# A change to a kernel

A Trainium2 kernel in raw Bass. Each change is traced through the code before it is run; then its result is given, and at the end why.

## The inputs

From the reference program:

~~~python
kernel_name = 'mk_prb_d1_jaxref_r8_7a434a'
_drawn_inputs = setup_inputs
def setup_inputs(seed: int=0):
    np.random.seed(seed)
    _w = jnp.asarray
    def _L0_attn_setup():
        import jax, jax.numpy as jnp
        import numpy as np
        B, N, D = (8, 128, 512)
        H = 8
        HEAD_DIM = D // H
        E = HEAD_DIM // H
        key = jax.random.key(seed)
        ks = jax.random.split(key, 7)
        s = 0.02
        return {'x': jax.random.normal(ks[0], (B, N, D), dtype=jnp.float32), 'Wqk_w': jax.random.normal(ks[1], (2 * HEAD_DIM, D), dtype=jnp.float32) * s, 'Wqk_b': jnp.zeros((2 * HEAD_DIM,), dtype=jnp.float32), 'Wv_w': jax.random.normal(ks[2], (HEAD_DIM, D), dtype=jnp.float32) * s, 'Wv_b': jnp.zeros((HEAD_DIM,), dtype=jnp.float32), 'Wo_w': jax.random.normal(ks[3], (D, HEAD_DIM), dtype=jnp.float32) * s, 'Wo_b': jnp.zeros((D,), dtype=jnp.float32)}
    _L0_attn_in = _L0_attn_setup()
    def _L0_ffn_setup():
        import jax, jax.numpy as jnp
        import numpy as np
        TOP_K = 2
        key = jax.random.key(seed)
        k0, k1, k2 = jax.random.split(key, 3)
        B, S, D, H, E = (4, 256, 512, 512, 8)
        sc = 1.0 / np.sqrt(D).astype(np.float32)
        x = jax.random.normal(k0, (B, S, D), dtype=jnp.float32)
        W_gate = jax.random.normal(k1, (D, E), dtype=jnp.float32) * sc
        b_gate = jnp.zeros((E,), dtype=jnp.float32)
        W_e = jax.random.normal(k2, (E, D, H), dtype=jnp.float32) * sc
        b_e = jnp.zeros((E, H), dtype=jnp.float32)
        return {'x': x, 'W_gate': W_gate, 'b_gate': b_gate, 'W_e': W_e, 'b_e': b_e}
    _L0_ffn_in = _L0_ffn_setup()
    _d = {'L0_attn_x': _L0_attn_in['x'], 'L0_attn_Wqk_w': _L0_attn_in['Wqk_w'], 'L0_attn_Wqk_b': _L0_attn_in['Wqk_b'], 'L0_attn_Wv_w': _L0_attn_in['Wv_w'], 'L0_attn_Wv_b': _L0_attn_in['Wv_b'], 'L0_attn_Wo_w': _L0_attn_in['Wo_w'], 'L0_attn_Wo_b': _L0_attn_in['Wo_b'], 'L0_ffn_W_gate': _L0_ffn_in['W_gate'], 'L0_ffn_b_gate': _L0_ffn_in['b_gate'], 'L0_ffn_W_e': _L0_ffn_in['W_e'], 'L0_ffn_b_e': _L0_ffn_in['b_e']}
    _x0 = _d['L0_attn_x']
    _d['L0_attn_x'] = jax.random.normal(jax.random.fold_in(jax.random.key(seed), 1), (4, 512, 512), dtype=_x0.dtype)
    del _x0
    return _d
def setup_inputs(seed=0):
    import zlib
    import numpy as np
    out = dict(_drawn_inputs(seed))
    spreads = {'L0_attn_Wqk_b': (0.0, 0.8),
     'L0_attn_Wv_b': (0.0, 0.8),
     'L0_attn_Wo_b': (0.0, 0.1),
     'L0_ffn_b_gate': (0.0, 0.1),
     'L0_ffn_b_e': (0.0, 0.1)}
    factors = {'L0_attn_Wqk_w': 8.0, 'L0_attn_Wv_w': 8.0, 'L0_attn_Wo_w': 8.0}
    for name, (base, spread) in spreads.items():
        noise = np.random.default_rng([zlib.crc32(name.encode()), seed]).standard_normal(out[name].shape)
        drawn = base * np.exp(spread * noise) if base else spread * noise
        out[name] = jnp.asarray(drawn.astype(out[name].dtype))
    for name, factor in factors.items():
        out[name] = (out[name] * factor).astype(out[name].dtype)
    return out
~~~

## The kernel

This version passes the check below. Parts that the changes do not touch are left out, as marked.

~~~python
from contextlib import ExitStack
import concourse.bass as bass
from concourse import mybir
F32 = mybir.dt.float32
F32R = mybir.dt.float32r
BF16 = mybir.dt.bfloat16
I32 = mybir.dt.int32
U32 = mybir.dt.uint32
ALU = mybir.AluOpType
ACT = mybir.ActivationFunctionType
AX = mybir.AxisListType
P = 128
B, N, D = 4, 512, 512
T = B * N
NT = T // P
KC = D // P
H, HE = 8, 8
HD = H * HE
G = 2
HG = H // G
NE, F = 8, 512
QT = N // P
NS = (2 * T + NE * (P - 1)) // P
NSE = NS + NS % 2
NC = 2 * NT
EPS = 1e-5
BY_128 = 1.5 * 2.0 ** 30
VC = HE + 1
V0 = 2 * HD
GC = V0 + H * VC
PW = GC + NE
RI = 6
RW = 5
RING = 3
GROUPS = ((0, 2), (2, 4), (4, 6), (6, 8), (8, 12), (12, 16))
RX = 14
XF = 10
LATE = 4
NW = 2 * LATE
SCALES_AT = {2: 4, 4: 5}
SPLIT_STEP = dict(zip((2, 4, 6, 8, 10, 11, 12, 13), range(NW)))
W_STEP = {step - 3: c for step, c in SPLIT_STEP.items() if c >= 1}
LATE_STEP = {12: (LATE,), 13: (LATE + 1,), 15: (LATE + 2, LATE + 3)}
LATE_USES = [len(range(k, NW, RW)) for k in range(NE - LATE)]
AFTER = NE - 1
K_LAY, Q_LAY = (0, 1, 1, 1), (0, 2, 0, 2)
FREE_0, FREE_1 = NT, 2 * NT
SCORES_AT = 5, 21
FIRST_UNIT_AT = NS - 2
assert SCORES_AT[0] + H * QT // 2 <= SCORES_AT[1] and SCORES_AT[1] + H * QT // 2 <= FIRST_UNIT_AT
FIRST_HALF, HALVES = 2, 48
def attention_and_experts(nc, x, wqk, bqk, wv, bv, wo, bo, wg, bg, we, be, out):
    x_rows = x.rearrange("b n d -> (b n) d")
    out_rows = out.rearrange("b n d -> (b n) d")
    xn_dram = nc.dram_tensor("xn_rows", (T, D), F32).ap()
    y_dram = nc.dram_tensor("expert_rows", (NS * P, F), F32).ap()
    ctx = ExitStack()
    with ctx:
        def sb(name, shape, dt, where=ctx):
            return where.enter_context(nc.sbuf_tensor(name, shape, dt))
        def sem(name):
            return ctx.enter_context(nc.semaphore(name))
        ident = sb("ident", [P, P], F32)
        before = sb("before", [P, P], BF16)
# ... lines 65 to 70 left out
        wo_hi = sb("wo_hi", [P, D], F32R)
        wo_lo = sb("wo_lo", [P, D], F32R)
        proj = sb("proj", [P, NT, PW], F32)
# ... lines 74 to 122 left out
        res = sb("res", [P, 4, D], F32)
        o_sum = sb("o_sum", [P, 2, N], F32)
# ... lines 125 to 134 left out
        probs = sb("probs", [P, 2, HG, N], F32)
        k_t3 = sb("k_t3", [P, G, N], F32R)
        q_t3 = sb("q_t3", [P, G, N], F32R)
        o_t = sb("o_t", [P, N], F32R)
        acc = sb("acc", [P, NT, D], F32)
# ... lines 140 to 142 left out
        ps_l = ctx.enter_context(nc.psum_tensor("ps_l", [P, 4, 512], F32))
        ps_r = ctx.enter_context(nc.psum_tensor("ps_r", [P, RING, 512], F32))
        ps_o = ctx.enter_context(nc.psum_tensor("ps_o", [P, 512], F32))
        ps_y, ps_t = ps_l[:, 0:2, :], ps_l[:, 2:4, :]
# ... lines 147 to 192 left out
        misc_filled = sem("misc_filled")
# ... lines 194 to 198 left out
        exp_done = sem("exp_done")
        pv_done = sem("pv_done")
        o_kept = sem("o_kept")
        o_laid = sem("o_laid")
        acc_in = [sem(f"acc_in{i}") for i in range(NT)]
        ya_in = [sem(f"ya_in{i}") for i in range(NT)]
        yb_in = [sem(f"yb_in{i}") for i in range(NT)]
        y_relu = sem("y_relu")
        half_bias = sem("half_bias")
        res_made = sem("res_made")
        res_out = [sem(f"res_out{s}") for s in range(4)]
        def unit_jobs(b, u):
            plan = {(0, 2): [("max", 1, 1)], (0, 3): [("k", 3, 0)], (0, 4): [("k", 3, 1)], (0, 5): [("q", 3, 0)], (0, 7): [("q", 3, 1)],
                    (1, 0): [("max", 2, 0)], (2, 0): [("max", 2, 1)], (2, 5): [("max", 3, 0)], (3, 2): [("max", 3, 1)]}.get((b, u), [])
            last = {2: [("o", b - 1, 1)], 3: [("turn", b - 1, 0)], 4: [("out", b - 1, 0)], 5: [("out", b - 1, 1)],
                    6: [("out", b - 1, 2)], 7: [("out", b - 1, 3)]}.get(u, [])
            return plan + (last if b >= 1 else []) + ([("o", b, 0)] if u == 6 else [])
        def tile_jobs(n):
            return {14: [("max", 0, 0)], 18: [("k", 1, 0), ("k", 1, 1)],
                    20: [("q", 1, 0), ("q", 1, 1)], 22: [("max", 0, 1)], 30: [("max", 1, 0)], 32: [("k", 2, 0), ("k", 2, 1)],
                    34: [("q", 2, 0), ("q", 2, 1)], FIRST_UNIT_AT: [("first", 0, j) for j in range(HG)]}.get(n, [])
        def batch_scores(b, first, count):
            return [("score", b, HG * (a // (HG * QT)) + a % HG, a // HG % QT) for a in range(first, first + count)]
        def tile_scores(n):
            for b in range(2):
                k = n - SCORES_AT[b]
                if 0 <= k < H * QT // 2 and k % 2 == 0:
                    return batch_scores(b, 2 * k, HG)
            return []
        def tile_maxima(n):
            for b in range(2):
                k = n - SCORES_AT[b]
                if 0 <= k < H * QT // 2:
                    return batch_scores(b, 2 * k, 2)
            return []
        def spread_scores():
            halves = [[] for t in range(2 * 2 * HG * B)]
            left = [("score", b, g * HG + j, i) for b in range(2, B) for g in range(G) for i in range(QT) for j in range(HG)]
            for k in range(HALVES):
                t = FIRST_HALF + k
                for n in range(2 * H * QT * k // HALVES, 2 * H * QT * (k + 1) // HALVES):
                    taken = [item[2] % HG for item in halves[t]] + [2 * (t % 2), 2 * (t % 2) + 1]
                    item = [item for item in left if item[2] % HG not in taken][0]
                    left.remove(item)
                    halves[t].append(item)
            return halves
        half_scores = spread_scores()
        TAIL = ("o", 0), ("o", 1), ("turn", 0), ("out", 0), ("out", 1), ("turn", 1), ("out", 2), ("out", 3)
        ring = [("k", 0, 0), ("k", 0, 1), ("q", 0, 0), ("q", 0, 1)]
        for n in range(NS):
            ring += tile_scores(n) + tile_jobs(n)
        for b in range(B):
            for u in range(2 * HG):
                t = 2 * (2 * HG * b + u)
                ring += half_scores[t] + unit_jobs(b, u) + half_scores[t + 1]
        in_tiles = 4 + sum(len(tile_scores(n) + tile_jobs(n)) for n in range(NS))
        in_bank = {item: n % (RING + 1) if n < in_tiles else (n - in_tiles) % RING for n, item in enumerate(ring)}
        user_before = {item: [other for other in ring[:n] if in_bank[other] == in_bank[item]][-1:] for n, item in enumerate(ring)}
        KEPT = ("k", "q", "max", "turn", "first")
        score_no = {item: n for n, item in enumerate(item for item in ring if item[0] == "score")}
        misc_no = {item: n for n, item in enumerate(item for item in ring if item[0] != "score")}
        act_no = {item: n for n, item in enumerate(item for item in ring if item[0] in KEPT)}
        dve_no = {item: n for n, item in enumerate(item for item in ring if item[0] not in KEPT)}
        group_scores = {(b, g): [item for item in ring if item[0] == "score" and item[1] == b and item[2] // HG == g] for b in range(B) for g in range(G)}
        def ring_bank(item):
            return ps_r[:, in_bank[item], :] if in_bank[item] < RING else ps_o[:]
        def wait_kept(eng, item):
            if item[0] in KEPT:
                eng.wait_ge(freed_by_act, act_no[item] + 1)
            else:
                eng.wait_ge(freed_by_dve, dve_no[item] + 1)
        def wait_bank(eng, item):
            for other in user_before[item]:
                wait_kept(eng, other)
        def wait_filled(eng, job):
            eng.wait_ge(misc_filled, misc_no[job] + 1)
        def wait_tail(eng, kind, part):
            eng.wait_ge(misc_filled, len(misc_no) + TAIL.index((kind, part)) + 1)
        def logit_pair(half):
            return (ps_t, ps_y)[half]
        def tail_bank(i):
            return (ps_l[:, 2, :], ps_l[:, 3, :], ps_r[:, 2, :], ps_o[:])[i]
        def v_columns(ap):
            return ap[:, :, V0:GC].rearrange("p c (h e) -> p c h e", e=VC)
        ramp_ps, lower_ps = ps_t[:, 0, 0:P], ps_t[:, 0, P:P + NE * NE].rearrange("p (e f) -> p e f", e=NE)
        place = ps_t[:, 0, 2 * P:2 * P + NT * NE].rearrange("p (i e) -> p i e", e=NE)
        slot_f = ps_t[:, 0, 3 * P:3 * P + NC].rearrange("p (r i) -> p r i", r=2)
        assert P + NE * NE <= 2 * P and NT * NE <= P and (NT - 2) % 2 == 0
        slot_t = ps_t[:, 0, 3 * P + NC:3 * P + 2 * NC].rearrange("p (r i) -> p r i", r=2)
        wp_ps = ps_r[:, 0:2, :].rearrange("p a (c n) -> p (a c) n", c=2)[:, :, 0:3 * HD]
        def x_buf(i):
            at = i % RX
            if at < RI:
                return row_in[:, at, :]
            return w_split[:, NE - 1, (at - RI) // KC, (at - RI) % KC, :].bitcast(F32)
        def x_landed(eng, i):
            eng.wait_ge(x_in[i % RX], 16 * (i // RX + 1))
        def weight_buf(n):
            return w_split[:, NE - 2, 0, n, :].bitcast(F32)
        def norm_group(i):
            return [first <= i < end for first, end in GROUPS].index(True)
        def lay_out(eng, step, steps, b, which):
            s, first, hi_at, lo_at, laid = ((0, 0.0, (2, 10), 18, q_laid[b]) if which == "q" else
                                            (1, 1.0, (2, 18), 10, k_laid[b]))
            exact = proj[:, QT * b:QT * (b + 1), 0:2 * HD].rearrange("p i (h e s) -> p i h e s", e=HE, s=2)[:, :, :, :, s]
            heads = lay[(Q_LAY if which == "q" else K_LAY)[b]][:].rearrange("p i (h c) -> p i h c", c=32)
            for at in hi_at:
                eng.tensor_copy(heads[:, :, :, at:at + HE].bitcast(F32R), exact).then_inc(step, 1)
            eng.memset(heads[:, :, :, 0:2], first).then_inc(step, 1)
            steps[0] += 3
            eng.wait_ge(step, steps[0])
            eng.tensor_tensor(heads[:, :, :, lo_at:lo_at + HE], exact, heads[:, :, :, hi_at[0]:hi_at[0] + HE],
                              ALU.subtract).then_inc(laid, 1)
        block = ctx.enter_context(nc.Block())
        @block.sync
        def _(sp):
            def load_x(i):
                if i >= RX:
                    sp.wait_ge(xn_made, i - RX + 1)
                sp.dma_start(x_buf(i), x_rows[i * P:(i + 1) * P, :]).then_inc(x_in[i % RX], 16)
            def load_w(c):
                if c >= RW:
                    sp.wait_ge(w_hi_made, c - RW + 1)
                e, half = divmod(c, 2)
                src = we[e].rearrange("(c p) h -> p c h", p=P)[:, 2 * half:2 * half + 2, :]
                sp.dma_start(w_split[:, e, 1, 2 * half:2 * half + 2, :].bitcast(F32), src).then_inc(w_in[c % RW], 16)
            def load_late(e):
                sp.wait_ge(w_hi_made, RW * (LATE_USES[e - LATE] - 1) + e - LATE + 1)
                if e == NE - 1:
                    sp.wait_ge(xn_made, RX)
                sp.dma_start(w_split[:, e, 1, :, :].bitcast(F32), we[e].rearrange("(c p) h -> p c h", p=P)).then_inc(w_in[e - LATE], 16)
            for i in range(XF - 2):
                load_x(i)
            load_w(0)
            for i in range(XF - 2, XF):
                load_x(i)
            for i in range(NT):
                sp.wait_ge(xn_made, i + 1)
                sp.dma_start(xn_dram[i * P:(i + 1) * P, :], row_mid[:, i % 4, :]).then_inc(xn_out[i % 4], 16)
                if i + XF < NT:
                    load_x(i + XF)
                if i in W_STEP:
                    load_w(W_STEP[i])
                for e in LATE_STEP.get(i, ()):
                    load_late(e)
            sp.wait_ge(projected, NT)
            sp.wait_ge(proj_kept, NT)
            sp.wait_ge(w_lo_made, NW)
            sp.wait_ge(w_hi_made, NW)
            sp.dma_start(bias_e[:], be.rearrange("(a e) h -> a e h", a=1).to_broadcast([P, NE, F])).then_inc(bias_e_in, 16)
            for n in range(NS):
                sp.wait_ge(y_done, n + 1)
                sp.dma_start(y_dram[n * P:(n + 1) * P, :], row_mid[:, n % 4, :]).then_inc(y_out[n % 4], 16)
            def load_acc(i):
                sp.dma_start(acc[:, i, :], x_rows[i * P:(i + 1) * P, :]).then_inc(acc_in[i], 16)
            def store(i):
                if i < NT - QT:
                    wait_kept(sp, ("out", i // QT, i % QT))
                else:
                    sp.wait_ge(res_made, i - (NT - QT) + 1)
                sp.dma_start(out_rows[i * P:(i + 1) * P, :], res[:, i % 4, :]).then_inc(res_out[i % 4], 16)
            sp.wait_ge(y_made, NS)
            for i in range(NT):
                load_acc(i)
            for i in range(NT):
                store(i)
            for s in range(4):
                sp.wait_ge(res_out[s], 16 * NT // 4)
        @block.gpsimd
        def _(pool):
            steps = [0]
            def link(ins):
                steps[0] += 1
                ins.then_inc(pool_step, 1)
                pool.wait_ge(pool_step, steps[0])
# ... lines 374 to 387 left out
            def root(g):
                ts = slice(*GROUPS[g])
                pool.wait_ge(var_ready, g + 1)
                link(pool.tensor_scalar(small[:, 0, ts], mv[:, ts, 1], EPS, None, ALU.add))
                pool.tensor_tensor(small[:, 2, ts], small[:, 0, ts], small[:, 4, ts], ALU.pow).then_inc(root_ready, 1)
            def pool_scales(g):
                ts = slice(*GROUPS[g])
                mean, d, r, a, s = mv[:, ts, 0], small[:, 0, ts], small[:, 2, ts], small[:, 1, ts], small[:, 3, ts]
                pool.wait_ge(var_ready, g + 1)
                link(pool.tensor_scalar(d, mv[:, ts, 1], EPS, None, ALU.add))
                link(pool.tensor_tensor(r, d, small[:, 4, ts], ALU.pow))
                link(pool.tensor_tensor(a, r, d, ALU.mult))
                link(pool.tensor_tensor(d, a, r, ALU.mult))
                link(pool.tensor_scalar(a, d, 0.5, -1.5, ALU.mult, ALU.add))
                link(pool.tensor_tensor(s, a, r, ALU.mult))
                pool.tensor_tensor(small[:, 6, ts], mean, s, ALU.mult).then_inc(norm_ready, 1)
                pool.tensor_scalar(small[:, 5, ts], s, -1.0, None, ALU.mult).then_inc(norm_ready, 1)
            def low_half(c):
                e, half = divmod(c, 2)
                pool.wait_ge(w_in[c % RW], 16 * (c // RW + 1))
                pool.wait_ge(w_hi_made, c + 1)
                cs = slice(2 * half, 2 * half + 2)
                pool.tensor_tensor(w_split[:, e, 1, cs, :], w_split[:, e, 1, cs, :].bitcast(F32), w_split[:, e, 0, cs, :].bitcast(F32),
                                   ALU.subtract).then_inc(w_lo_made, 1)
# ... lines 412 to 440 left out
            def gather(n):
                if n >= RI:
                    pool.wait_ge(rows_turned, n - RI + 1)
                pool.indirect_dma_start(row_in[:, n % RI, :], None, xn_dram,
                                        bass.IndirectOffsetOnAxis(ap=gather_i[:, n:n + 1], axis=0)).then_inc(rows_in[n % RI], 16)
# ... lines 446 to 475 left out
            def add_rows(i, r, before_it, landed):
                pool.wait_ge(before_it[i], 16)
                pool.indirect_dma_start(acc[:, i, :], None, y_dram,
                                        bass.IndirectOffsetOnAxis(ap=slots_i[:, r, i:i + 1], axis=0),
                                        compute_op=ALU.add).then_inc(landed[i], 16)
# ... lines 481 to 486 left out
        def _(act):
            def row(ap):
                return ap.rearrange("(a d) -> a d", a=1).to_broadcast([P, ap.shape[0]])
# ... lines 490 to 502 left out
            def split_w(c):
                e, half = divmod(c, 2)
                if c < NW:
                    act.wait_ge(w_in[c % RW], 16 * (c // RW + 1))
                else:
                    act.wait_ge(w_in[e - LATE], 16 * (LATE_USES[e - LATE] + 1))
                act.activation(w_split[:, e, 0, 2 * half:2 * half + 2, :], w_split[:, e, 1, 2 * half:2 * half + 2, :].bitcast(F32),
                               ACT.Copy).then_inc(w_hi_made, 1)
            def hi(i):
                act.wait_ge(turned, i + 1)
                if i >= 2:
                    act.wait_ge(projected, i - 1)
                act.activation(t_hi[:, i % 2, :], ps_t[:, i % 2, :], ACT.Copy).then_inc(hi_made, 1)
# ... lines 516 to 540 left out
            act.activation(ramp_ps, ramp[:], ACT.Copy).then_inc(ramp_ready, 1)
            act.activation(lower_ps, lower[:], ACT.Copy).then_inc(ramp_ready, 1)
            for c in range(NW, NW + 4):
                split_w(c)
            act.wait_ge(tiles_hot, 1)
            tiles = hot_tile[:].rearrange("p (r i) n -> p r i n", r=2)
            for i in range(NT):
# ... lines 548 to 550 left out
                act.activation(hot_val[:, g % 3].rearrange("p (r k) n -> p r k n", r=2)[:, :, k, :], tiles[:, :, i, :],
                               ACT.Copy, scale=token_f[:, i:i + 1]).then_inc(values_hot, 1)
            for c in range(NW + 4, NW + 6):
                split_w(c)
            def rows_high(n):
                act.wait_ge(rows_turned, n + 1)
                if n >= 2:
                    act.wait_ge(y_made, n - 1)
                act.activation(t_hi[:, n % 2, :], ps_t[:, n % 2, :], ACT.Copy).then_inc(rows_hi, 1)
            def relu(n):
                act.wait_ge(y_biased, n + 1)
                act.activation(row_mid[:, n % 4, :], row_mid[:, n % 4, :], ACT.Relu, scale=0.5).then_inc(y_relu, 1)
            def keep(kind, b, g):
                job = (kind, b, g)
                wait_filled(act, job)
                if kind == "first":
                    act.wait_ge(y_made, FREE_1)
                    act.activation(probs[:, 0, g, :], ring_bank(job), ACT.Exp).then_inc(freed_by_act, 1)
                    return
                if kind == "k":
                    if b == 2:
                        act.wait_ge(y_made, FREE_1)
                    dst = k_t[b][:, g, :]
                elif kind in ("q", "max"):
                    dst = q_t[b][:, g, :]
                else:
                    if b >= 1:
                        wait_filled(act, ("out", b - 1, QT - 1))
                    dst = o_t[:]
                act.activation(dst, ring_bank(job), ACT.Copy).then_inc(freed_by_act, 1)
            def exponentials(n, half):
                act.wait_ge(logits_ready, 2 * n + half - 1)
                if n == 1:
                    act.wait_ge(y_made, NS)
                if half == 0 and n >= 2:
                    act.wait_ge(pv_done, n - 1)
                act.activation(probs[:, n % 2, 2 * half:2 * half + 2, :], logit_pair(half), ACT.Exp).then_inc(exp_done, 1)
            for job in ring[0:4]:
                keep(*job)
            for n in range(NS + 1):
                if n < NS:
                    rows_high(n)
                if n == 1:
                    for c in range(NW + 6, 2 * NE):
                        split_w(c)
                if n == NS:
# ... lines 597 to 604 left out
            def keep_o(b, g):
                act.wait_ge(pv_done, 2 * HG * b + HG * (g + 1))
                if 2 * b + g >= 2:
                    wait_filled(act, ("o", b - 1, g))
                act.activation(o_sum[:, g, :], ps_o[:], ACT.Copy).then_inc(o_kept, 1)
            for b in range(B):
                for u in range(2 * HG):
# ... lines 612 to 614 left out
                            exponentials(n, half)
                        if half == 0:
                            for job in unit_jobs(b, u):
                                if job[0] in KEPT:
                                    keep(*job)
                    if u == 0 and b >= 1:
                        keep_o(b - 1, 1)
                    if u == HG:
                        keep_o(b, 0)
            halves = [slice(N // 2 * part, N // 2 * (part + 1)) for part in range(2)]
            act.wait_ge(pv_done, 2 * HG * B)
            wait_filled(act, ("o", B - 2, 1))
            for part in range(2):
                act.activation(o_sum[:, 1, halves[part]], ps_o[:, halves[part]], ACT.Copy).then_inc(o_kept, 1)
            wait_filled(act, ("out", B - 2, QT - 1))
            for part in range(2):
                wait_tail(act, "turn", part)
                act.activation(o_t[:, halves[part]], ps_y[:, part, halves[part]], ACT.Copy).then_inc(o_kept, 1)
        @block.vector
        def _(dve):
            steps = [0]
            def link(ins):
                steps[0] += 1
                ins.then_inc(dve_step, 1)
                dve.wait_ge(dve_step, steps[0])
            def moments(i):
                x_landed(dve, i)
                link(dve.bn_stats(stats[:, i % 4, :], x_buf(i)))
                dve.bn_aggr(mv[:, i, :], stats[:, i % 4, :]).then_inc(dve_step, 1)
                steps[0] += 1
            def variance(g):
                ts = slice(*GROUPS[g])
                dve.wait_ge(dve_step, steps[0])
                dve.tensor_scalar(ps_o[:, ts], mv[:, ts, 1], EPS, None, ALU.add).then_inc(var_ready, 1)
            ENDS = {end - 1 for first, end in GROUPS[2:]}
            def later_moments(i):
                x_landed(dve, i)
                link(dve.bn_stats(stats[:, i % 4, :], x_buf(i)))
                dve.bn_aggr(mv[:, i, :], stats[:, i % 4, :]).then_inc(var_ready if i in ENDS else dve_step, 1)
                steps[0] += i not in ENDS
            def scales(g):
                ts = slice(*GROUPS[g])
                r, mean = small[:, 2, ts], mv[:, ts, 0]
                d, a, c, s = (ps_o[:, k * NT:(k + 1) * NT][:, ts] for k in range(4))
                dve.wait_ge(var_ready, g + 1)
                dve.wait_ge(root_ready, g + 1)
                link(dve.scalar_tensor_tensor(out=a, in0=r, scalar=-0.5, in1=d, op0=ALU.mult, op1=ALU.mult))
                link(dve.scalar_tensor_tensor(out=c, in0=r, scalar=1.0, in1=a, op0=ALU.mult, op1=ALU.mult))
                link(dve.scalar_tensor_tensor(out=s, in0=c, scalar=1.5, in1=r, op0=ALU.add, op1=ALU.mult))
                dve.scalar_tensor_tensor(out=small[:, 6, ts], in0=mean, scalar=-1.0, in1=s,
                                         op0=ALU.mult, op1=ALU.mult).then_inc(norm_ready, 1)
                dve.tensor_copy(small[:, 5, ts], s).then_inc(norm_ready, 1)
            def low(i):
                dve.wait_ge(hi_made, i + 1)
                if i >= 2:
                    dve.wait_ge(projected, i - 1)
                dve.tensor_tensor(t_lo[:, i % 2, :], ps_t[:, i % 2, :], t_hi[:, i % 2, :].bitcast(F32),
                                  ALU.subtract).then_inc(lo_made, 1)
            def keep_proj(i):
                dve.wait_ge(projected, i + 1)
                if i == 0:
                    dve.wait_ge(biases_in, 48)
                    dve.wait_ge(sums_ready, 4)
                dve.tensor_tensor(proj[:, i, :], ps_y[:, i % 2, 0:PW], bias_p[:], ALU.add).then_inc(proj_kept, 1)
            def top(i):
                dve.wait_ge(proj_kept, i + 1)
                logits = proj[:, i, GC:PW]
                link(dve.max(top_v[:, i, :], logits))
                dve.max_index(top_i[:, i, :], top_v[:, i, :], logits).then_inc(dve_step, 1)
                steps[0] += 1
# ... lines 685 to 716 left out
            def choose(first, end, chosen):
                ts = slice(first, end)
                dve.wait_ge(dve_step, steps[0])
                link(dve.tensor_copy(top_f[:, :, ts], top_i[:, ts, 0:2].rearrange("p i r -> p r i")))
                link(dve.tensor_tensor(pick[:, :, ts], ramp[:, 0:NE].unsqueeze(1).unsqueeze(1).to_broadcast([P, 2, end - first, NE]),
                                       top_f[:, :, ts].unsqueeze(3).to_broadcast([P, 2, end - first, NE]), ALU.is_equal))
                dve.tensor_tensor(chosen, pick[:, 0, ts], pick[:, 1, ts], ALU.add).then_inc(mask_ready, 1)
# ... lines 724 to 762 left out
            def late_low(c):
                e, half = divmod(c, 2)
                dve.wait_ge(w_in[e - LATE], 16 * (LATE_USES[e - LATE] + 1))
                dve.wait_ge(w_hi_made, c + 1)
                cs = slice(2 * half, 2 * half + 2)
                dve.tensor_tensor(w_split[:, e, 1, cs, :], w_split[:, e, 1, cs, :].bitcast(F32), w_split[:, e, 0, cs, :].bitcast(F32),
                                  ALU.subtract).then_inc(w_lo_made, 1)
            dve.wait_ge(w_lo_made, NW)
            late_low(NW)
            def rows_low(n):
                dve.wait_ge(rows_hi, n + 1)
                dve.tensor_tensor(t_lo[:, n % 2, :], ps_t[:, n % 2, :], t_hi[:, n % 2, :].bitcast(F32),
                                  ALU.subtract).then_inc(rows_lo, 1)
            dve.wait_ge(experts_known, 1)
            dve.wait_ge(bias_e_in, 16)
            def maximum(item):
                kind, b, h, i = item
                dve.wait_ge(scores_ready, score_no[item] + 1)
                if b >= 2 and item == group_scores[b, 0][0]:
                    dve.wait_ge(max_laid, 2 * (b - 1))
                dve.tensor_reduce(row_max[:, b % 2, h, i:i + 1], ring_bank(item), AX.X, ALU.max).then_inc(freed_by_dve, 1)
            def lay_max(b, g):
                wait_kept(dve, group_scores[b, g][-1])
                dve.wait_ge(q_laid[b], 1)
                mx = row_max[:, b % 2, HG * g:HG * (g + 1), :].rearrange("p h i -> p i h")
                heads = lay[Q_LAY[b]][:].rearrange("p i (h c) -> p i h c", c=32)[:, :, HG * g:HG * (g + 1), :]
                link(dve.tensor_scalar(heads[:, :, :, 0].bitcast(F32R), mx, -1.0, None, ALU.mult))
                dve.scalar_tensor_tensor(out=heads[:, :, :, 1], in0=mx, scalar=-1.0, in1=heads[:, :, :, 0],
                                         op0=ALU.mult, op1=ALU.subtract).then_inc(max_laid, 1)
# ... lines 792 to 809 left out
            def lay_o(b, g):
# ... lines 811 to 821 left out
                dve.tensor_tensor(o_tok[:, :, HD + g * HG * HE:HD + (g + 1) * HG * HE], o_exact[:, :, cs],
                                  o_tok[:, :, cs], ALU.subtract).then_inc(o_laid, 1)
            def result(b, i):
                n = QT * b + i
                job = ("out", b, i)
                dve.wait_ge(yb_in[n], 16)
                if n >= 4:
                    dve.wait_ge(res_out[n % 4], 16 * (n // 4))
                wait_filled(dve, job)
                dve.tensor_tensor(res[:, n % 4, :], ring_bank(job), acc[:, n, :], ALU.add).then_inc(freed_by_dve, 1)
            def serve(jobs):
                for kind, b, g in jobs:
                    if kind == "o":
                        lay_o(b, g)
                    elif kind == "out":
                        result(b, g)
# ... lines 838 to 846 left out
            def lay_half(piece):
                wait_tail(dve, "o", piece)
                tiles = range(QT // 2 * piece, QT // 2 * (piece + 1))
                ts = slice(tiles[0], tiles[-1] + 1)
                cs = slice(HG * HE, 2 * HG * HE)
                sums = ps_r[:, piece, :].rearrange("p (i j c) -> p i j c", j=HG, c=32)
                exact = o_exact[:, :, cs].rearrange("p i (j e) -> p i j e", e=HE)
                link(dve.reciprocal(o_inv[:, ts], sums[:, ts, :, HE]))
                link(dve.tensor_tensor(exact[:, ts], sums[:, ts, :, 0:HE], o_inv[:, ts].unsqueeze(3).to_broadcast([P, QT // 2, HG, HE]), ALU.mult))
                link(dve.tensor_copy(o_tok[:, ts, cs].bitcast(F32R), o_exact[:, ts, cs]))
                dve.tensor_tensor(o_tok[:, ts, HD + HG * HE:HD + 2 * HG * HE], o_exact[:, ts, cs], o_tok[:, ts, cs],
                                  ALU.subtract).then_inc(o_laid, 1)
            for piece in range(2):
                lay_half(piece)
            for i in range(QT):
                n = QT * (B - 1) + i
                dve.wait_ge(yb_in[n], 16)
                dve.wait_ge(res_out[n % 4], 16 * (n // 4))
                wait_tail(dve, "out", i)
                dve.tensor_tensor(res[:, n % 4, :], tail_bank(i), acc[:, n, :], ALU.add).then_inc(res_made, 1)
        @block.tensor
        def _(pe):
            def unread_ones(count):
                for _ in range(count):
                    pe.matmul(ps_r[:, 2, :], ones[:], ones[:].unsqueeze(1).to_broadcast([P, KC, P]), start=True, stop=True)
# ... lines 872 to 874 left out
            for c in range(KC):
                pe.transpose(ps_r[:, c // 2, (c % 2) * 256:(c % 2) * 256 + P], weight_buf(0)[:, c * P:(c + 1) * P], ident[:])
                mm = pe.transpose(ps_r[:, c // 2, (c % 2) * 256 + P:(c % 2) * 256 + P + HD], weight_buf(1)[0:HD, c * P:(c + 1) * P],
                                  ident[0:HD, 0:HD])
            mm.then_inc(weights_turned, 1)
            unread_ones(2)
            def turn(i):
                pe.wait_ge(xn_made, i + 1)
                if i >= 2:
                    pe.wait_ge(lo_made, i - 1)
                for c in range(KC):
                    mm = pe.transpose(ps_t[:, i % 2, c * P:(c + 1) * P], row_mid[:, i % 4, c * P:(c + 1) * P], ident[:])
                mm.then_inc(turned, 1)
            def project(i):
                pe.wait_ge(hi_made, i + 1)
# ... lines 890 to 896 left out
                for c in range(KC):
                    ks = slice(c * P, (c + 1) * P)
                    for a, w in ((t_hi, wp_hi), (t_hi, wp_lo), (t_lo, wp_hi)):
                        mm = pe.matmul(ps_y[:, i % 2, 0:PW], a[:, i % 2, ks], w[:, c, :], start=(n == 0), stop=(n == 3 * KC - 1))
                        n += 1
                mm.then_inc(projected, 1)
            for i in range(NT):
                turn(i)
# ... lines 905 to 913 left out
            def fill(kind, b, g):
                job = (kind, b, g)
                wait_bank(pe, job)
                bank = ring_bank(job)
                if kind in ("k", "q", "max"):
                    if kind == "k":
                        pe.wait_ge(k_laid[b], 1)
                    elif kind == "q":
                        pe.wait_ge(q_laid[b], 1)
                    else:
                        pe.wait_ge(max_laid, 2 * b + g + 1)
                    src = lay[(K_LAY if kind == "k" else Q_LAY)[b]]
                    for i in range(QT):
                        mm = pe.transpose(bank[:, i * P:(i + 1) * P], src[:, i, g * P:(g + 1) * P], ident[:])
                elif kind == "o":
                    pe.wait_ge(o_kept, 2 * b + g + 1)
                    for i in range(QT):
                        mm = pe.transpose(bank[:, i * P:(i + 1) * P], o_sum[:, g, i * P:(i + 1) * P], ident[:])
                elif kind == "turn":
                    pe.wait_ge(o_laid, 2 * b + 2)
                    for i in range(QT):
                        mm = pe.transpose(bank[:, i * P:(i + 1) * P], o_tok[:, i, :], ident[:])
                else:
                    wait_kept(pe, ("turn", b, 0))
                    ts = slice(g * P, (g + 1) * P)
                    pe.matmul(bank, o_t[:, ts], wo_hi[:], start=True, stop=False)
                    mm = pe.matmul(bank, o_t[:, ts], wo_lo[:], start=False, stop=True)
                mm.then_inc(misc_filled, 1)
            def scores(item):
                kind, b, h, i = item
                g, rows = h // HG, slice(32 * (h % HG), 32 * (h % HG) + 32)
                if item == group_scores[b, g][0]:
                    wait_kept(pe, ("k", b, g))
                    wait_kept(pe, ("q", b, g))
                wait_bank(pe, item)
                pe.matmul(ring_bank(item), q_t[b][rows, g, i * P:(i + 1) * P], k_t[b][rows, g, :], start=True, stop=True).then_inc(scores_ready, 1)
            def first_logits(job):
                rows = slice(32 * job[2], 32 * job[2] + 32)
                wait_kept(pe, ("max", 0, 0))
                wait_bank(pe, job)
                pe.matmul(ring_bank(job), k_t[0][rows, 0, 0:P], q_t[0][rows, 0, :], start=True, stop=True).then_inc(misc_filled, 1)
            def logits(b, u, half):
                g, kt = divmod(u, QT)
                n = 2 * HG * b + u
                if n >= 2:
                    pe.wait_ge(exp_done, 2 * n + half - 3)
                elif half == 1:
                    pe.wait_ge(y_biased, NS)
                else:
                    pe.wait_ge(rows_lo, NS)
                if kt == 0 and half == 0:
                    wait_kept(pe, ("max", b, g))
                for k in range(2):
                    j = 2 * half + k
                    rows = slice(32 * j, 32 * j + 32)
                    mm = pe.matmul(logit_pair(half)[:, k, :], k_t[b][rows, g, kt * P:(kt + 1) * P], q_t[b][rows, g, :], start=True, stop=True)
                mm.then_inc(logits_ready, 1)
            def values(b, u):
                g, kt = divmod(u, QT)
                n = 2 * HG * b + u
                if n == 0:
                    wait_kept(pe, ("first", 0, HG - 1))
                else:
                    pe.wait_ge(exp_done, 2 * n)
                if n == 0:
                    wait_kept(pe, [item for item in ring if in_bank[item] == RING][-1])
                elif kt == 0:
                    pe.wait_ge(o_kept, 2 * b + g)
                for j in range(HG):
                    mm = pe.matmul(ps_o[32 * j:32 * j + VC, :], proj[:, QT * b + kt, V0 + (g * HG + j) * VC:V0 + (g * HG + j + 1) * VC], probs[:, n % 2, j, :],
                                   start=(kt == 0), stop=(kt == QT - 1))
                mm.then_inc(pv_done, 1)
            def unread(count, columns=D):
                for _ in range(count):
                    pe.matmul(ps_t[:, 1, 0:columns], wo_hi[:, 0:P], wo_hi[:, 0:columns], start=True, stop=True)
            unread(2)
            pe.wait_ge(mask_ready, 2)
            counts = ps_y[:, 0, 0:(NT + 1) * NE].rearrange("p (i e) -> p i e", e=NE)
            last = NT - 1
            pe.matmul(counts[:, :, :], before[:], mask[:, :, :], start=True, stop=False)
            for i in range(last):
# ... lines 995 to 999 left out
            mm = pe.matmul(counts[:, NT, :], ones[:], mask_last[:, 0, :], start=False, stop=True)
            mm.then_inc(counted, 1)
            unread(12)
            for job in ring[0:2]:
                fill(*job)
            unread(4)
            for c in range(NC):
# ... lines 1007 to 1011 left out
                if c % 4 == 3 and c < NC - 1:
                    mm.then_inc(hot_used, 1)
                    unread(1 if c // 4 < 4 else 0, D // 2)
            mm.then_inc(tokens_found, 1)
            for job in ring[2:4]:
                fill(*job)
            unread(10)
            def turn_rows(n):
                pe.wait_ge(rows_in[n % RI], 16 * (n // RI + 1))
                if n >= 2:
                    pe.wait_ge(rows_lo, n - 1)
                for c in range(KC):
                    mm = pe.transpose(ps_t[:, n % 2, c * P:(c + 1) * P], row_in[:, n % RI, c * P:(c + 1) * P], ident[:])
                mm.then_inc(rows_turned, 1)
            pe.wait_ge(experts_known, 1)
            turn_rows(0)
            for n in range(NS):
# ... lines 1029 to 1040 left out
                for c in range(KC):
                    ks = slice(c * P, (c + 1) * P)
                    for a, w in ((t_hi, 0), (t_hi, 1), (t_lo, 0)):
                        rhs = w_split[:, 0:last + 1, w, c, :][:, bass.ds(e, 1), :].rearrange("p a h -> p (a h)")
                        mm = pe.matmul(ps_y[:, n % 2, :], a[:, n % 2, ks], rhs, start=(k == 0), stop=(k == 3 * KC - 1))
                        k += 1
                mm.then_inc(y_made, 1)
                for item in tile_scores(n):
                    scores(item)
# ... lines 1050 to 1054 left out
            for b in range(B):
                for u in range(2 * HG):
                    n = 2 * HG * b + u
                    if n == 0:
                        continue
                    logits(b, u, 0)
                    for item in half_scores[2 * n]:
                        scores(item)
                    if n == 1:
                        values(0, 0)
                    for job in unit_jobs(b, u):
                        fill(*job)
                    logits(b, u, 1)
                    for item in half_scores[2 * n + 1]:
                        scores(item)
                    if n >= 2:
                        values(*divmod(n - 1, 2 * HG))
            values(B - 1, 2 * HG - 1)
            for kind, part in TAIL:
                if kind == "o":
                    pe.wait_ge(o_kept, 2 * B + part)
                    pe.wait_ge(freed_by_act, len(act_no))
                    pe.wait_ge(freed_by_dve, len(dve_no))
                    for i in range(QT // 2 * part, QT // 2 * (part + 1)):
                        mm = pe.transpose(ps_r[:, part, i * P:(i + 1) * P], o_sum[:, 1, i * P:(i + 1) * P], ident[:])
                elif kind == "turn":
                    pe.wait_ge(o_laid, 2 * B + part)
                    for i in range(QT // 2 * part, QT // 2 * (part + 1)):
                        mm = pe.transpose(ps_y[:, part, i * P:(i + 1) * P], o_tok[:, i, :], ident[:])
                else:
                    pe.wait_ge(o_kept, 2 * B + 2 + part // 2)
                    ts = slice(part * P, (part + 1) * P)
                    pe.matmul(tail_bank(part), o_t[:, ts], wo_hi[:], start=True, stop=False)
                    mm = pe.matmul(tail_bank(part), o_t[:, ts], wo_lo[:], start=False, stop=True)
                mm.then_inc(misc_filled, 1)
_INS = ['L0_attn_x', 'L0_attn_Wqk_w', 'L0_attn_Wqk_b', 'L0_attn_Wv_w', 'L0_attn_Wv_b', 'L0_attn_Wo_w', 'L0_attn_Wo_b',
        'L0_ffn_W_gate', 'L0_ffn_b_gate', 'L0_ffn_W_e', 'L0_ffn_b_e']
_OUTS = [((B, N, D), 'float32')]
def kernel(**inputs):
    import numpy as _np
    import concourse.bacc as _bacc
    from concourse import mybir as _mybir
# ... lines 1097 to 1099 left out
    for name in _INS:
        a = _np.ascontiguousarray(inputs[name])
        arrays[f"in_{name}_dram"] = a
        args.append(nc.dram_tensor(f"in_{name}_dram", a.shape, _mybir.dt.from_np(a.dtype), kind="ExternalInput").ap())
    for i, (shape, dtype) in enumerate(_OUTS):
        dt = _mybir.dt.from_np(_np.dtype(dtype))
        args.append(nc.dram_tensor(f"out_{i}_dram", shape, dt, kind="ExternalOutput").ap())
# ... lines 1107 to 1110 left out
~~~

## The check

Each version is built for the chip and then run in the instruction-level simulator with its race detector on. The run must end, and the outputs must be finite and agree with the reference within bounds. A version can fail by a data race, a semaphore race, a deadlock, NaN or inf, wrong values, a read of memory that it has not written, or a refusal by the build. The simulator fills memory that was never written with NaN and refuses most reads of bytes that still belong to an earlier tile. The race detector takes semaphore waits and drains, with what follows from them, as order. Queue order serves between TensorE's matmuls and transposes, except in the row-tile case below; on another engine it does not order a compute instruction's write after an earlier compute instruction's read, whatever the distance. It also counts as data races, when nothing orders them, two engines on one PSUM bank and 32-partition quadrant, reads included; two matmuls from different row tiles of one tiling mode into one bank and quadrant; and two Pool instructions in which different Q7 cores both read or both write the same 16 partitions, the cores being counted from each operand's start partition. A wait on an engine's compute instruction covers its earlier compute instructions. Most reads of SBUF or PSUM bytes last written under another tensor's name are refused, padding included.

## Change 1, to the kernel above

~~~diff
--- before.py
+++ after.py
@@ -206,6 +206,7 @@
         y_relu = sem("y_relu")
         half_bias = sem("half_bias")
         res_made = sem("res_made")
+        last_made = sem("last_made")
         res_out = [sem(f"res_out{s}") for s in range(4)]
         def unit_jobs(b, u):
             plan = {(0, 2): [("max", 1, 1)], (0, 3): [("k", 3, 0)], (0, 4): [("k", 3, 1)], (0, 5): [("q", 3, 0)], (0, 7): [("q", 3, 1)],
@@ -243,7 +244,9 @@
                     halves[t].append(item)
             return halves
         half_scores = spread_scores()
-        TAIL = ("o", 0), ("o", 1), ("turn", 0), ("out", 0), ("out", 1), ("turn", 1), ("out", 2), ("out", 3)
+        TAIL = ("o", 0), ("o", 1), ("turn", 0), ("out", 0), ("turn", 1), ("out", 1), ("out", 2), ("out", 3)
+        LAST = 2 * HG * B - 1
+        query_halves = [slice(N // 2 * part, N // 2 * (part + 1)) for part in range(2)]
         ring = [("k", 0, 0), ("k", 0, 1), ("q", 0, 0), ("q", 0, 1)]
         for n in range(NS):
             ring += tile_scores(n) + tile_jobs(n)
@@ -277,7 +280,7 @@
         def logit_pair(half):
             return (ps_t, ps_y)[half]
         def tail_bank(i):
-            return (ps_l[:, 2, :], ps_l[:, 3, :], ps_r[:, 2, :], ps_o[:])[i]
+            return (ps_l[:, 2, :], ps_r[:, 2, :], ps_o[:], ps_l[:, 3, :])[i]
         def v_columns(ap):
             return ap[:, :, V0:GC].rearrange("p c (h e) -> p c h e", e=VC)
         ramp_ps, lower_ps = ps_t[:, 0, 0:P], ps_t[:, 0, P:P + NE * NE].rearrange("p (e f) -> p e f", e=NE)
@@ -354,8 +357,10 @@
             def store(i):
                 if i < NT - QT:
                     wait_kept(sp, ("out", i // QT, i % QT))
+                elif i < NT - 1:
+                    sp.wait_ge(res_made, i - (NT - QT) + 1)
                 else:
-                    sp.wait_ge(res_made, i - (NT - QT) + 1)
+                    sp.wait_ge(last_made, 1)
                 sp.dma_start(out_rows[i * P:(i + 1) * P, :], res[:, i % 4, :]).then_inc(res_out[i % 4], 16)
             sp.wait_ge(y_made, NS)
             for i in range(NT):
@@ -584,7 +589,8 @@
                     act.wait_ge(y_made, NS)
                 if half == 0 and n >= 2:
                     act.wait_ge(pv_done, n - 1)
-                act.activation(probs[:, n % 2, 2 * half:2 * half + 2, :], logit_pair(half), ACT.Exp).then_inc(exp_done, 1)
+                for cs in query_halves if (n, half) == (LAST, 1) else [slice(0, N)]:
+                    act.activation(probs[:, n % 2, 2 * half:2 * half + 2, cs], logit_pair(half)[:, :, cs], ACT.Exp).then_inc(exp_done, 1)
             for job in ring[0:4]:
                 keep(*job)
             for n in range(NS + 1):
@@ -621,15 +627,17 @@
                         keep_o(b - 1, 1)
                     if u == HG:
                         keep_o(b, 0)
-            halves = [slice(N // 2 * part, N // 2 * (part + 1)) for part in range(2)]
-            act.wait_ge(pv_done, 2 * HG * B)
             wait_filled(act, ("o", B - 2, 1))
             for part in range(2):
-                act.activation(o_sum[:, 1, halves[part]], ps_o[:, halves[part]], ACT.Copy).then_inc(o_kept, 1)
+                act.wait_ge(pv_done, LAST + 1 + part)
+                act.activation(o_sum[:, 1, query_halves[part]], ps_o[:, query_halves[part]], ACT.Copy).then_inc(o_kept, 1)
             wait_filled(act, ("out", B - 2, QT - 1))
             for part in range(2):
                 wait_tail(act, "turn", part)
-                act.activation(o_t[:, halves[part]], ps_y[:, part, halves[part]], ACT.Copy).then_inc(o_kept, 1)
+                act.activation(o_t[:, query_halves[part]], ps_y[:, part, query_halves[part]], ACT.Copy).then_inc(o_kept, 1)
+            act.wait_ge(res_out[(NT - 1) % 4], 16 * ((NT - 1) // 4))
+            wait_tail(act, "out", QT - 1)
+            act.activation(res[:, (NT - 1) % 4, :], tail_bank(QT - 1), ACT.Copy).then_inc(last_made, 1)
         @block.vector
         def _(dve):
             steps = [0]
@@ -858,7 +866,7 @@
                                   ALU.subtract).then_inc(o_laid, 1)
             for piece in range(2):
                 lay_half(piece)
-            for i in range(QT):
+            for i in range(QT - 1):
                 n = QT * (B - 1) + i
                 dve.wait_ge(yb_in[n], 16)
                 dve.wait_ge(res_out[n % 4], 16 * (n // 4))
@@ -979,10 +987,18 @@
                     wait_kept(pe, [item for item in ring if in_bank[item] == RING][-1])
                 elif kt == 0:
                     pe.wait_ge(o_kept, 2 * b + g)
-                for j in range(HG):
-                    mm = pe.matmul(ps_o[32 * j:32 * j + VC, :], proj[:, QT * b + kt, V0 + (g * HG + j) * VC:V0 + (g * HG + j + 1) * VC], probs[:, n % 2, j, :],
-                                   start=(kt == 0), stop=(kt == QT - 1))
-                mm.then_inc(pv_done, 1)
+                for part, cs in enumerate(query_halves if n == LAST else [slice(0, N)]):
+                    if part == 1:
+                        pe.wait_ge(exp_done, 2 * n + 1)
+                    for j in range(HG):
+                        heads = slice(V0 + (g * HG + j) * VC, V0 + (g * HG + j + 1) * VC)
+                        mm = pe.matmul(ps_o[32 * j:32 * j + VC, cs], proj[:, QT * b + kt, heads], probs[:, n % 2, j, cs], start=(kt == 0), stop=(kt == QT - 1))
+                    mm.then_inc(pv_done, 1)
+            def last_rows(part):
+                pe.wait_ge(yb_in[NT - 1], 16)
+                pe.wait_ge(exp_done, 2 * LAST - 1)
+                cs = query_halves[part]
+                pe.matmul(tail_bank(QT - 1)[:, cs], ident[:], acc[:, NT - 1, cs], start=True, stop=False)
             def unread(count, columns=D):
                 for _ in range(count):
                     pe.matmul(ps_t[:, 1, 0:columns], wo_hi[:, 0:P], wo_hi[:, 0:columns], start=True, stop=True)
@@ -1062,13 +1078,17 @@
                         scores(item)
                     if n == 1:
                         values(0, 0)
+                    if n == LAST:
+                        logits(b, u, 1)
                     for job in unit_jobs(b, u):
                         fill(*job)
-                    logits(b, u, 1)
+                    if n < LAST:
+                        logits(b, u, 1)
                     for item in half_scores[2 * n + 1]:
                         scores(item)
                     if n >= 2:
                         values(*divmod(n - 1, 2 * HG))
+            last_rows(0)
             values(B - 1, 2 * HG - 1)
             for kind, part in TAIL:
                 if kind == "o":
@@ -1077,6 +1097,10 @@
                     pe.wait_ge(freed_by_dve, len(dve_no))
                     for i in range(QT // 2 * part, QT // 2 * (part + 1)):
                         mm = pe.transpose(ps_r[:, part, i * P:(i + 1) * P], o_sum[:, 1, i * P:(i + 1) * P], ident[:])
+                    if part == 1:
+                        mm.then_inc(misc_filled, 1)
+                        last_rows(1)
+                        continue
                 elif kind == "turn":
                     pe.wait_ge(o_laid, 2 * B + part)
                     for i in range(QT // 2 * part, QT // 2 * (part + 1)):
@@ -1084,7 +1108,7 @@
                 else:
                     pe.wait_ge(o_kept, 2 * B + 2 + part // 2)
                     ts = slice(part * P, (part + 1) * P)
-                    pe.matmul(tail_bank(part), o_t[:, ts], wo_hi[:], start=True, stop=False)
+                    pe.matmul(tail_bank(part), o_t[:, ts], wo_hi[:], start=(part < QT - 1), stop=False)
                     mm = pe.matmul(tail_bank(part), o_t[:, ts], wo_lo[:], start=False, stop=True)
                 mm.then_inc(misc_filled, 1)
 _INS = ['L0_attn_x', 'L0_attn_Wqk_w', 'L0_attn_Wqk_b', 'L0_attn_Wv_w', 'L0_attn_Wv_b', 'L0_attn_Wo_w', 'L0_attn_Wo_b',
~~~

### Trace

1. The hunks in order.
- A new semaphore `last_made`.
- `TAIL` puts ("turn",1) ahead of ("out",1). `LAST = 2*HG*B - 1` = 31, and `query_halves` is columns 0:256 and 256:512.
- `tail_bank` becomes ps_l bank 2, ps_r bank 2, ps_o, ps_l bank 3.
- `store(15)` waits `last_made` instead of `res_made`.
- `exponentials(31, 1)` becomes two activations, with one `exp_done` increment each.
- ACT's tail copies of `ps_o` wait `pv_done` at 32 and 33. ACT also makes the last result row in `res[:, 3, :]`.
- DVE's result loop runs three trips instead of four.
- `values(LAST)` runs in two column halves, with two `pv_done` increments. `last_rows(part)` is new and writes ps_l bank 3 through the identity.
- For n = 31, `logits(b,u,1)` moves ahead of the unit's jobs. `last_rows(0)` goes before `values(3,7)`.
- `last_rows(1)` goes after ("o",1).
- The ("out",3) matmul starts with `start=False`.

2. `exp_done` counts. Unit n's half 0 brings the count to 2n-1 and its half 1 to 2n, since `logits` for n≥2 waits `2 * n + half - 3`. For n = 1 these are 1 and 2; for n = 30, 59 and 60; for n = 31, half 0 gives 61 and the two pieces of half 1 give 62 and 63. `values(LAST)` waits `exp_done` at 62 for columns 0:256 of heads 2 and 3, then at 63 for part 1. Heads 0 and 1 were complete at 61. Every `probs` byte read is therefore written. `last_rows(0)` waits 61, so ACT has finished reading ps_t, which includes ps_l bank 3, before that bank is overwritten. These counts close.

3. The moved logits. `logits(3,7,1)` waits `exp_done` at 62+1-3 = 60, given by the second half of unit 30. Does this wait for something PE issues later? ACT's half 1 of unit 30 needs logits that PE issued one unit earlier. The job passed over is ("out",2,3). The half-score lists stop at index 49 (`FIRST_HALF + k`, k up to 47), so indices 62 and 63 are empty. The order of `misc_filled` increments is unchanged because `logits` increments only `logits_ready`. No cycle shows in the printed lines; ACT's loop head there (lines 612 to 614) is left out.

4. `pv_done` counts. `values(0..30)` give 31, part 0 of `values(31)` gives 32, and part 1 gives 33. ACT's tail is:
`act.wait_ge(pv_done, LAST + 1 + part)`
`act.activation(o_sum[:, 1, query_halves[part]], ps_o[:, query_halves[part]], ACT.Copy)`
So at `pv_done` = 32 ACT reads `ps_o[:, 0:256]` on all 128 partitions. The data in those columns is final, since part 0 of kt = 3 is the last accumulation there.

5. What does PE do meanwhile? After the part 0 increment it runs
`if part == 1: pe.wait_ge(exp_done, 2 * n + 1)`
and then four matmuls into `ps_o[32 * j:32 * j + VC, 256:512]`, for j = 0..3, one in each quadrant. `ps_o` is [P, 512] in F32, which is 2 KiB a partition: one bank. So ACT's read of columns 0:256 and PE's write of columns 256:512 touch the same bank in all four quadrants.

6. Does anything order the two?
- PE after ACT: part 1 waits only `exp_done` ≥ 63. That increment comes from ACT's second activation of `exponentials(31,1)`, which precedes the copy in ACT's program. It says nothing about the copy, whose increment is `o_kept`. PE first waits for that `o_kept` in the later ("o", 0) step (`pe.wait_ge(o_kept, 2 * B + part)`, value 8).
- ACT after PE: the copy's wait at 32 is met by part 0 alone. Part 1's increment is the 33rd, waited on only by the second copy. The `wait_filled(act, ("o", B - 2, 1))` in front concerns a fill issued in unit 26, since u = 2 of b = 3 carries ("o", 2, 1). It precedes part 1.
Neither direction is ordered.

7. Do the disjoint columns save it? The Trainium skill's PSUM page says that a different address in the same bank and quadrant still collides, reads included, and that PSUM should be guarded by bank and quadrant rather than by address. The check counts two engines on one bank and quadrant as a data race. The replaced code waited `pv_done` at `2 * HG * B` once, after every `values` matmul, so this conflict is new. The same shape recurs nowhere else in ACT's tail: the turn copies read ps_y bank 0 for part 0 while PE's turn 1 writes ps_y bank 1.

8. The accumulation in ps_l bank 3. `last_rows(0)` writes columns 0:256 with `start=True`, then `last_rows(1)` writes columns 256:512 with `start=True` too. By the Trainium skill's PSUM page, a start clears the written bits over the whole 2 KiB bank in the quadrants written. So the second start clears the bits of columns 0:256, whose data stays. ("out",3) then runs with `start=False` over all 512 columns. On columns 0:256 its first matmul finds clear bits and overwrites; on columns 256:512 it adds. The rows of `acc[:, 15, 0:256]` are lost from the last tile: the residual and both expert contributions. On a chip that would give finite wrong values even if the race were absent.

9. The rest of the tail. `o_kept` is 7 before the tail (four halves 0, three halves 1), 8 and 9 after the `o_sum` copies, 10 and 11 after the `o_t` copies. ("out",1) waits 10 and needs columns 128:256, which the first `o_t` copy gives. ("out",2) waits 11 and then writes `ps_o`, long read by then. ("out",1) writes ps_r bank 2, freed by the `freed_by_act` and `freed_by_dve` waits in the ("o", …) steps. `res_made` reaches 3, and stores 12 to 14 wait 1 to 3. Store 15 waits `last_made`, and ACT waits `res_out[3]` at 48 before it rewrites `res[:, 3, :]`. `acc[:, 15, :]` is covered by `yb_in[15]`. These close.

10. Weighing. Step 6 holds on every schedule, because no path of waits joins the first tail copy and the part 1 matmuls, and it is met in the run before the outputs are compared. Step 8 is a certain wrong result, but only the final comparison would show it. The forecast is a data race: a PSUM bank conflict on `ps_o` between ACT's read and PE's second column half.

Verdict before the run: it fails with a data race (chance of passing: 3 in 100).

### Result

The version failed with a data race.

~~~text
PsumBankConflict: PSUM bank conflict (core 0): Activation READ(ps_o) and the earlier PE WRITE(ps_o) both use PSUM bank 7, partitions 0-31, and nothing orders them: the earlier instruction is PE instruction #1543 and engine Activation is only synchronized with PE instructions through #1542.
Prior Instruction I-7417 :  PE Matmult wait:S[exp_done]>=63 out=[dt.float32@ps_o_set+256:[[512, 9], [1, 256]]] in=[dt.float32@probs_set+2304:[[4096, 128], [1, 256]], dt.float32@proj_set+3284:[[3328, 128], [1, 9]]] start_tensor_calc=False stop_tensor_calc=True tile_size=(128, 32) tile_position=(0, 0) 
Current Instruction I-1445 : ACT Activation wait:S[pv_done]>=32 out=[dt.float32@o_sum_set+512:[[1024, 128], [1, 256]]] in=[dt.float32@ps_o_set:[[512, 128], [1, 256]], 0, 1, 0] func=ActivationFunctionType.Copy  update:S[o_kept]++1
~~~

## Trying a fix

Step 6 found it: PE instruction #1543 is part 1's j = 0 matmul, in `ps_o` bank 7, while ACT's wait at `pv_done` 32 reaches only #1542; both copies need 33. Step 8's second `start=True` also needs mending, so that columns 0:256 keep their written bits.

~~~diff
--- before.py
+++ after.py
@@ -630,5 +630,5 @@
             wait_filled(act, ("o", B - 2, 1))
             for part in range(2):
-                act.wait_ge(pv_done, LAST + 1 + part)
+                act.wait_ge(pv_done, LAST + 2)
                 act.activation(o_sum[:, 1, query_halves[part]], ps_o[:, query_halves[part]], ACT.Copy).then_inc(o_kept, 1)
             wait_filled(act, ("out", B - 2, QT - 1))
@@ -999,5 +999,5 @@
                 pe.wait_ge(exp_done, 2 * LAST - 1)
                 cs = query_halves[part]
-                pe.matmul(tail_bank(QT - 1)[:, cs], ident[:], acc[:, NT - 1, cs], start=True, stop=False)
+                pe.matmul(tail_bank(QT - 1)[:, cs], ident[:], acc[:, NT - 1, cs], start=(part == 0), stop=False)
             def unread(count, columns=D):
                 for _ in range(count):
~~~

The 33rd `pv_done` increment is on the last `values` matmul, and PE reaches it without a tail `o_kept`, so the wait closes the bank conflict without a cycle. In ps_l bank 3 the single start clears all bits; `last_rows(1)` overwrites columns 256:512, and ("out", 3) then adds everywhere. No other PE write enters that bank between them. The remaining risk is a later tail conflict that the first failure hid, but the printed waits cover those banks. Chance of passing: 90 in 100.

The patched version stopped with an error in the simulator.

~~~text
RuntimeError: I-7417: start=False matmul into ps_o outside an open accumulation group in that PSUM bank (none started, already stopped, or the data belongs to another group): missing start=True?
~~~

### A second try, on top of the first

The bank conflict is gone, and a fault that it hid now shows. I-7417 is the matmul of the first message: `values(3, 7)`, part 1, j = 0, into `ps_o` columns 256:512 with `start=False`. At kt = 3, part 0 already carries `stop=(kt == QT - 1)`, true, and so closes each quadrant's accumulation group opened at kt = 0. Part 1 then continues a closed group. The change's column loop set this off by stopping in both halves. The stop must come only with the piece that ends at column N, which leaves every undivided call as it was. The same slip of groups divided by columns sits in `last_rows`: part 1 continues a group that part 0 opened over other columns only. One opening matmul over all 512 columns gives ("out", 3) a single group whose every element is written.

~~~diff
--- before.py
+++ after.py
@@ -993,11 +993,10 @@
                     for j in range(HG):
                         heads = slice(V0 + (g * HG + j) * VC, V0 + (g * HG + j + 1) * VC)
-                        mm = pe.matmul(ps_o[32 * j:32 * j + VC, cs], proj[:, QT * b + kt, heads], probs[:, n % 2, j, cs], start=(kt == 0), stop=(kt == QT - 1))
+                        mm = pe.matmul(ps_o[32 * j:32 * j + VC, cs], proj[:, QT * b + kt, heads], probs[:, n % 2, j, cs], start=(kt == 0), stop=(kt == QT - 1 and cs.stop == N))
                     mm.then_inc(pv_done, 1)
-            def last_rows(part):
+            def last_rows():
                 pe.wait_ge(yb_in[NT - 1], 16)
                 pe.wait_ge(exp_done, 2 * LAST - 1)
-                cs = query_halves[part]
-                pe.matmul(tail_bank(QT - 1)[:, cs], ident[:], acc[:, NT - 1, cs], start=(part == 0), stop=False)
+                pe.matmul(tail_bank(QT - 1), ident[:], acc[:, NT - 1, :], start=True, stop=False)
             def unread(count, columns=D):
                 for _ in range(count):
@@ -1089,5 +1088,5 @@
                     if n >= 2:
                         values(*divmod(n - 1, 2 * HG))
-            last_rows(0)
+            last_rows()
             values(B - 1, 2 * HG - 1)
             for kind, part in TAIL:
@@ -1098,8 +1097,4 @@
                     for i in range(QT // 2 * part, QT // 2 * (part + 1)):
                         mm = pe.transpose(ps_r[:, part, i * P:(i + 1) * P], o_sum[:, 1, i * P:(i + 1) * P], ident[:])
-                    if part == 1:
-                        mm.then_inc(misc_filled, 1)
-                        last_rows(1)
-                        continue
                 elif kind == "turn":
                     pe.wait_ge(o_laid, 2 * B + part)
~~~

Part 0 now leaves the `ps_o` groups open and part 1 closes them before either ACT copy reads, at `pv_done` 33. The ("o", 1) step returns to the shared `misc_filled` increment, so the tail still gives eight. The ps_l bank 3 group opens once at full width and ("out", 3) ends it. What remains is the simulator's view of a stop on half the columns, and of an F32 opening followed by F32R matmuls; both look legal. Chance of passing: 88 in 100.

The patched version passed the check.

The pass confirms that `pv_done` 33 orders both copies after part 1 and that one stop, at column N, serves both halves; it was not run on a chip. It cures the conflict but gives up the overlap of the first copy with part 1. "The same slip of groups divided by columns sits in `last_rows`" is false: part 0's start clears the whole bank's written bits, so `start=False` there overwrites. Merging the halves gave up their split, and no run tested that hunk alone. Moving the stop changes only a flag without observable effect on the chip, so that hunk quiets the simulator's rule; the bank conflict was cured by the first try's wait.

## Why change 1 failed

The deciding rule, in both the check and the Trainium skill's PSUM page: two engines on one bank and quadrant, with nothing to order them, conflict even at disjoint columns. `ps_o` is a single bank. Before change 1, ACT waited `pv_done` at `2 * HG * B` = 32 while each unit gave one increment, so every matmul was covered.

The second fault has its own rule. For matmuls called as these are, the simulator accepts `start=False` only inside an open accumulation group of that bank. A stop on some of the columns closes the group for the bank's other columns too, in the quadrants written. Before the change one matmul for each head carried the stop, over all columns, and nothing followed it. The same PSUM page says that on the chip a stop has no observable effect, so this fault is one of the simulator's rule, unlike the first.

A chip would be harmed if the accesses overlap: the page records `PSUM_COLLISION` and wrong reads. Not run.

The trace in hindsight. The forecast was right. Steps 4 to 6 decided it, and they hold.

Step 3 ends partly on left-out lines: the loop head that paces ACT's exponentials is not printed. The patched version keeps the moved logits and passes in the simulator.

Step 8's second fault, `start=True` in both `last_rows` calls, was reached by no run, since the first try already removed the second start. Its wrong values on a chip are therefore not run. The patched version opens that bank once, at full width.

The trace did not follow the stop flags of `values(LAST)`: both halves carried a stop, and the second half continued a closed group. The first try's run showed it. Step 10's words that only the final comparison would show the fault of step 8 therefore do not hold: with the race gone, the run would have stopped at this matmul, before any comparison.

To carry over. When one accumulation in a PSUM bank is split by columns so that another engine may read the first half early, check that the matmuls of the second half go to another bank or another 32-partition quadrant, or are ordered with that read. Check too that a second `start=True` in the same bank and quadrant does not clear the written bits of the first half, and that the first half's stop does not close the group that the second half continues.
